# A change to a kernel

A Trainium2 kernel in raw Bass. Each change is traced through the code before it is run; then its result is given, and at the end why.

## The inputs

From the reference program:

~~~python
kernel_name = 'mk_xattn_ffn_d4_seqx_r8_e5c9c8'
~~~

The reference program's inputs, by name, type and shape:

~~~text
x: float32 [8, 128, 256]
ctx_1024: float32 [8, 128, 128]
fside_BxSx2_0: float32 [8, 128, 2]
mask_BxS2_bf1: bool [8, 128]
L0_xattn_Wq: float32 [256, 256]
L0_xattn_Wkv: float32 [128, 512]
L0_xattn_Wout: float32 [256, 256]
L0_xattn_bout: float32 [256]
L0_ffn_w_router: float32 [256, 16]
L0_ffn_we1: float32 [16, 256, 128]
L0_ffn_we3: float32 [16, 256, 128]
L0_ffn_we2: float32 [16, 128, 256]
L0_ffn_ws1: float32 [256, 512]
L0_ffn_ws3: float32 [256, 512]
L0_ffn_ws2: float32 [512, 256]
L1_xattn_Wq: float32 [256, 2048]
L1_xattn_Wk: float32 [128, 1024]
L1_xattn_Wv: float32 [128, 1024]
L1_xattn_Wo: float32 [2048, 256]
L1_ffn_gate_w: float32 [1024, 256]
L1_ffn_up_w: float32 [1024, 256]
L1_ffn_down_w: float32 [256, 1024]
L2_xattn_Wq: float32 [256, 256]
L2_xattn_Wkv: float32 [128, 512]
L2_xattn_Wout: float32 [256, 256]
L2_xattn_bout: float32 [256]
L2_ffn_w_gate: float32 [1024, 256]
L2_ffn_w_up: float32 [1024, 256]
L2_ffn_w_down: float32 [256, 1024]
L3_xattn_Wq: float32 [256, 256]
L3_xattn_Wkv: float32 [128, 512]
L3_xattn_Wout: float32 [256, 256]
L3_xattn_bout: float32 [256]
L3_ffn_gate_w: float32 [16, 256]
L3_ffn_W1: float32 [16, 176, 256]
L3_ffn_W2: float32 [16, 256, 176]
L3_ffn_W3: float32 [16, 176, 256]
L3_ffn_Ws1: float32 [352, 256]
L3_ffn_Ws2: float32 [256, 352]
L3_ffn_Ws3: float32 [352, 256]
~~~

## The kernel

This version passes the check below. Parts that the changes do not touch are left out, as marked.

~~~python
from contextlib import ExitStack
import concourse.bass as bass
from concourse import mybir
F32 = mybir.dt.float32
F32R = mybir.dt.float32r
I32 = mybir.dt.int32
U8 = mybir.dt.uint8
ALU = mybir.AluOpType
ACT = mybir.ActivationFunctionType
AX_X = mybir.AxisListType.X
P = 128
B, S, D = 8, 128, 256
T = B * S
H = T // 2
KC = D // P
NT = H // P
# ... lines 17 to 22 left out
RW = 2304
# ... lines 24 to 36 left out
FFN_MX = [False, True, False, False]
# ... lines 38 to 44 left out
def build(nc, x_t, ctx_t, pos_rows, mask_row, mask_col, rope_w, rope_b, router_w, ffn_w0, ffn_w1,
          ffn_w2, ffn_w3, gqa_w, cols, ident_in, tri_in, out, n_phases=8):
    ffn_w = [ffn_w0, ffn_w1, ffn_w2, ffn_w3]
    PHASES = [("rope", 0), ("ffn", 0), ("gqa", 0), ("ffn", 1), ("rope", 1), ("ffn", 2), ("rope", 2),
              ("ffn", 3)][:n_phases]
    with ExitStack() as ctx:
        def sb(name, shape, dt=F32):
            return ctx.enter_context(nc.sbuf_tensor(name, shape, dt))
        def sem(name):
            return ctx.enter_context(nc.semaphore(name))
        def f32(ap):
            return ap.bitcast(F32)
        PS = ctx.enter_context(nc.psum_tensor("PS", [P, 8, 512], F32))
        cw_tab = {f: nc.dram_tensor(f"cw_tab{f}", [E, T], F32, kind="Internal").ap() for f in (0, 3)}
        turned = nc.dram_tensor("turned", [8, P, 2, H], F32, kind="Internal").ap()
        X = sb("X", [P, KC, T])
        h_hi_t = sb("h_hi_t", [P, KC, T], F32R)
        h_lo_t = sb("h_lo_t", [P, KC, T], F32R)
        h_tok = sb("h_tok", [P, 2 * NT, D])
        ctx_hi = sb("ctx_hi", [P, T], F32R)
        ctx_lo = sb("ctx_lo", [P, T], F32R)
        cos_t = sb("cos_t", [P, T])
        sin_t = sb("sin_t", [P, T])
        ident = sb("ident", [P, P])
        tri = sb("tri", [P, E, E])
        col = sb("col", [P, 28])
        turn_t = sb("turn_t", [P, 2, B, HD])
        turns = sb("turns", [P, 2, B, HD])
        pos8 = sb("pos8", [P, B, HD])
        bias_o = sb("bias_o", [P, 3, KC])
        wr_raw = sb("wr_raw", [P, 2, KC, E])
        wr_hi = sb("wr_hi", [P, 2, KC, E], F32R)
        wr_lo = sb("wr_lo", [P, 2, KC, E], F32R)
        st6 = sb("st6", [P, NT, 6])
# ... lines 79 to 84 stand in the diff
        ctx_raw = h_tok[:, 0:4, :].rearrange("p a b -> p (a b)")
        RSZ = 8 * T + 4 * 1024 + 2 * RW
        FSZ = 25984
        AR = sb("AR", [P, RSZ], F32R)
        AF = sb("AF", [P, FSZ])
        def carve(arena):
            at = [0]
# ... lines 92 to 99 left out
        rw_hi_t, rw_lo_t = r(RW), r(RW)
# ... lines 101 to 105 left out
        rw_raw = f(RW)
# ... lines 107 to 166 left out
        qw_a = f(2 * FW).rearrange("p (s n) -> p s n", s=2)
        qw_b = f(2 * FW).rearrange("p (s n) -> p s n", s=2)
        qw_s = f(2 * 3 * 32).rearrange("p (s i n) -> p s i n", s=2, i=3)
        qw = AF[:, FSZ - 8 * FW:FSZ].rearrange("p (c n) -> p c n", c=8)
        s_const, s_late, s_ctx = sem("s_const"), sem("s_late"), sem("s_ctx")
        s_x = [sem("s_x0"), sem("s_x1")]
        s_tab, s_cos = sem("s_tab"), sem("s_cos")
# ... lines 174 to 181 stand in the diff
        v_one, v_mm, v_ev = sem("v_one"), sem("v_mm"), sem("v_ev")
        rp_mm, rp_mul, rp_add, rp_hi, rp_klo, rp_qlo = (
            sem(n) for n in ("rp_mm", "rp_mul", "rp_add", "rp_hi", "rp_klo", "rp_qlo"))
        rp_wr, k_in, q_in = ([sem(f"{n}{i}") for i in range(2)] for n in ("rp_wr", "k_in", "q_in"))
        k_one, km, lg_mm, at_mx, mt_mm, mt_ok, st_mm, at_exp, at_av = (
            sem(n) for n in ("k_one", "km", "lg_mm", "at_mx", "mt_mm", "mt_ok", "st_mm", "at_exp", "at_av"))
        o_ev, o_bk, o_rc, a_ok, at_z, a_hi, a_lo, op_mm = (
            sem(n) for n in ("o_ev", "o_bk", "o_rc", "a_ok", "at_z", "a_hi", "a_lo", "op_mm"))
        w13_in, w2_in = [sem("w13_in0"), sem("w13_in1")], [sem("w2_in0"), sem("w2_in1")]
        cw_in = [sem("cw_in0"), sem("cw_in1")]
        w13_hi, w13_lo, w2_hi, w2_lo = (sem(n) for n in ("w13_hi", "w13_lo", "w2_hi", "w2_lo"))
        ab, sil, gm, g_cw, g_q, g_hi, g_lo, o_mm = (
            sem(n) for n in ("ab", "sil", "gm", "g_cw", "g_q", "g_hi", "g_lo", "o_mm"))
        r_pr, r_ev = sem("r_pr"), sem("r_ev")
        r_mm, r_sub, r_act, cw_ok, cw_turn, cw_row, cw_wr, cw_one = (
            sem(n) for n in ("r_mm", "r_sub", "r_act", "cw_ok", "cw_turn", "cw_row", "cw_wr", "cw_one"))
        q_step = sem("q_step")
        qw_ld, qw_1, qw_f, qw_2, qw_r, qw_ok = (
            [sem("qw_ld0"), sem("qw_ld1")], *(sem(n) for n in ("qw_1", "qw_f", "qw_2", "qw_r", "qw_ok")))
        qw_t = sem("qw_t")
        qg_f, qg_2, qg_r = sem("qg_f"), sem("qg_2"), sem("qg_r")
        lw_in = [sem("lw_in0"), sem("lw_in1")]
        lw_hi, lw_lo, lo_hi, lo_lo = (sem(n) for n in ("lw_hi", "lw_lo", "lo_hi", "lo_lo"))
        l_ctx, lq_mm, lq_ev, lk_mm, lk_ev, lv_mm, lv_ev = (
            sem(n) for n in ("l_ctx", "lq_mm", "lq_ev", "lk_mm", "lk_ev", "lv_mm", "lv_ev"))
        l_lg, l_add, l_max, l_sub, l_exp, l_sum, l_rcp, l_nrm, l_T, l_pT, l_av, l_ohi, l_olo, l_out = (
            sem(n) for n in ("l_lg", "l_add", "l_max", "l_sub", "l_exp", "l_sum", "l_rcp", "l_nrm", "l_T",
                             "l_pT", "l_av", "l_ohi", "l_olo", "l_out"))
        l_mk = sem("l_mk")
        s_out = sem("s_out")
# ... lines 212 to 214 left out
        def wait_x(eng, p, u):
            if p == 0:
                eng.wait_ge(s_x[u], 16)
            else:
                eng.wait_ge(x_out, 2 * (p - 1) + u + 1)
# ... lines 220 to 248 left out
        def quant_blocks(dve, step, src, ta, tb, s):
# ... lines 250 to 253 left out
            step(dve.tensor_scalar(sc, am, 1.0 / 448.0, 1e-30, ALU.mult, ALU.max))
            step(dve.reciprocal(rc, sc))
            blocks, over = scaled(ta, s[:, 2])
            step(dve.tensor_tensor(blocks, src.rearrange("p (n c) -> p n c", c=32), over, ALU.mult))
            step(dve.tensor_scalar(tb.bitcast(I32), ta.bitcast(I32), 0x7F800000, None, ALU.bitwise_and))
            return dve.tensor_scalar(tb, tb, 2.0 ** -6, FP8_ROUND, ALU.max, ALU.mult)
        def quant_front(dve, step, src, ta, tb, s):
# ... lines 261 to 265 left out
            step(dve.tensor_scalar(sc, am, 1.0 / 448.0, 1e-30, ALU.mult, ALU.max))
            step(dve.reciprocal(rc, sc))
            blocks, over = scaled(ta, s[:, 2])
            step(dve.tensor_tensor(blocks, blocks, over, ALU.mult))
            step(dve.tensor_scalar(tb.bitcast(I32), ta.bitcast(I32), 0x7F800000, None, ALU.bitwise_and))
            return dve.tensor_scalar(tb, tb, 2.0 ** -6, FP8_ROUND, ALU.max, ALU.mult)
        def quant_round(eng, step, ta, tb, s):
            step(eng.tensor_tensor(ta, ta, tb, ALU.add))
            step(eng.tensor_tensor(ta, ta, tb, ALU.subtract))
            blocks, over = scaled(ta, s[:, 1])
            return eng.tensor_tensor(blocks, blocks, over, ALU.mult)
# ... lines 277 to 283 left out
        def _(sp):
            sp.dma_start(ident[:], ident_in).then_inc(s_const, 16)
            sp.dma_start(col[:], cols).then_inc(s_const, 16)
            sp.dma_start(pos8[:], pos_rows.rearrange("b p d -> p b d")).then_inc(s_const, 16)
            sp.dma_start(ctx_raw, ctx_t).then_inc(s_ctx, 16)
            sp.dma_start(rw_raw[:, 4 * D:7 * D], rope_w[0][:, 4 * D:7 * D]).then_inc(rw_in0, 16)
            for u in range(2):
                sp.dma_start(X[:, :, half(u)], x_t.rearrange("(k p) t -> p k t", p=P)[:, :, half(u)]
                             ).then_inc(s_x[u], 16)
            sp.dma_start(rw_raw[:, 0:4 * D], rope_w[0][:, 0:4 * D]).then_inc(rw_in, 16)
            sp.dma_start(rw_raw[:, 7 * D:RW], rope_w[0][:, 7 * D:RW]).then_inc(rw_in, 16)
            sp.dma_start(bias_o[:], rope_b.rearrange("l p k -> p l k")).then_inc(s_late, 16)
# ... lines 296 to 305 stand in the diff
                    sp.dma_start(turned[t], f32(rot[:, t % 4])).then_inc(rp_wr[t % 2], 16)
                def read(t):
                    side, u, m = rot_place(t)
                    dst, arrived, parts = (K_all, k_in, (0, 0, 1)) if side == "k" else (f32(q_aug), q_in, (0, 1, 0))
                    sp.wait_ge(rp_wr[t % 2], 16 * (4 * a + t // 2 + 1))
                    for s, part in enumerate(parts):
                        sp.dma_start(dst[32 * s:32 * s + 32, GL * m:GL * m + GL, half(u)],
# ... lines 313 to 330 left out
            def ffn_loads(fi, p):
                n, cb = FFN_CHUNKS[fi], CHUNK_BASE[fi] - (8 if fi > 1 else 0)
                routed, rb = FFN_ROUTED[fi], ROUTED_BASE.get(fi)
                sp.wait_ge(x_out, 2 * p)
# ... lines 335 to 343 left out
                def cw_load(c):
# ... lines 345 to 351 left out
                    if len(spans) == 1:
                        lo, hi, e = spans[0]
                        spans = [(lo, (lo + hi) // 2, e), ((lo + hi) // 2, hi, e)]
                    if c - c0 >= 2:
                        sp.wait_ge(g_cw, 2 * (rb + c - c0) - 2)
                    for lo, hi, e in spans:
                        sp.dma_start(cw_t[lo:hi, c % 2, :],
# ... lines 359 to 364 stand in the diff
                        w_load(c, c % 2, False)
                    sp.wait_ge(cw_row, k + 1)
                    sp.dma_start(cw_tab[fi], r_lgT[0:E, :]).then_inc(cw_wr, 16)
                    sp.wait_ge(cw_wr, 16 * (k + 1))
                    for c in range(c0, 4):
                        cw_load(c)
                    for c in range(4, n):
# ... lines 372 to 380 left out
            def gqa_loads(p):
                sp.wait_ge(x_out, 2 * p)
# ... lines 383 to 395 left out
            for p, (kind, i) in enumerate(PHASES):
                if kind == "rope":
                    rope_moves(i, p)
                elif kind == "ffn" and not FFN_MX[i]:
                    ffn_loads(i, p)
                elif kind == "gqa":
                    gqa_loads(p)
            for u in range(2):
                sp.wait_ge(x_out, 2 * (len(PHASES) - 1) + u + 1)
                sp.dma_start(out.rearrange("(k p) t -> p k t", p=P)[:, :, half(u)],
                             X[:, :, half(u)]).then_inc(s_out, 16)
            sp.wait_ge(s_out, 32)
        @block.gpsimd
# ... lines 409 to 417 stand in the diff
                def add(t):
                    pool.wait_ge(rp_mul, 8 * a + t + 1)
                    pool.tensor_tensor(rot_a[t % 4], rot_a[t % 4], rot_b[t % 4],
                                       ALU.add).then_inc(rp_add, 1)
                def rest(t):
                    pool.wait_ge(rp_hi, 8 * a + t + 1)
                    pool.tensor_tensor(rot[:, t % 4, 1, :], rot_a[t % 4], f32(rot[:, t % 4, 0, :]),
                                       ALU.subtract).then_inc(rp_klo, 1)
                def masked(w):
# ... lines 427 to 432 left out
                    pool.tensor_tensor(k_msk[0:96, w % 4],
                                       K_all[0:96, GL * c + 2 * v:GL * c + 2 * v + 2, b * S:b * S + S]
                                       .unsqueeze(2).to_broadcast(shape),
                                       col[0:96, 2:6].unsqueeze(1).unsqueeze(3).to_broadcast(shape),
                                       ALU.mult).then_inc(km, 1)
# ... lines 438 to 443 left out
                add(4)
                rest(4)
                masked(UNITS * a)
                masked(UNITS * a + 1)
                add(5)
                rest(5)
                for i in range(2, UNITS):
# ... lines 451 to 459 stand in the diff
                    pool.tensor_tensor(w_lo_t[:, s, part], src, f32(w_hi_t[:, s, part]),
                                       ALU.subtract).then_inc(lo, 1)
                def route(c, s, i, u):
                    if u == 0:
                        pool.wait_ge(cw_in[s], 32 * (rb // 2 + i - WEIGHED_FROM[fi] // 2 + 1))
                    pool.wait_ge(gm, 2 * (cb + c) + u + 1)
                    pool.tensor_tensor(g_t[:, u, :], g_t[:, u, :], cw_t[:, s, half(u)],
                                       ALU.mult).then_inc(g_cw, 1)
# ... lines 468 to 475 left out
                def rounded(c, u):
                    m = 2 * c + u
                    ta, tb = q_sets[c % 2]
                    pool.wait_ge(qg_f, m + 1)
                    quant_round(pool, chain(pool, qg_2, 2 * m), ta[:, u, :], tb[:, u, :],
                                qs_by[:, 2 * (c % 2) + u]).then_inc(qg_r, 1)
                split(0, 0, slice(0, 2 * D), w13_hi, w13_lo)
# ... lines 483 to 488 stand in the diff
                        rounded(c, 0)
                        rounded(c, 1)
                    return
                if fi == 3:
                    pool.memset(cw_t[0:96, 0, :], 1.0).then_inc(cw_one, 1)
# ... lines 494 to 499 stand in the diff
                    chunk(2 * i + 1, 1, i, False, routed)
                for c in tail:
                    chunk(c, c % 2, c // 2, c == n - 1, routed)
            def gqa():
                def split(g, s, part, hi, lo):
                    pool.wait_ge(hi, g + 1)
                    pool.tensor_tensor(l_lo_t[:, s, part], l_raw[:, s, part], f32(l_hi_t[:, s, part]),
                                       ALU.subtract).then_inc(lo, 1)
# ... lines 508 to 511 left out
                def norm(g):
                    for u in range(2):
                        pool.wait_ge(l_rcp, 2 * g + u + 1)
                        v = ls_t[:, u].rearrange("p b h k -> p (b h) k")
                        pool.tensor_tensor(v, v, l_rc[:, u, :].unsqueeze(2).to_broadcast([P, 8, S]),
                                           ALU.mult).then_inc(l_nrm, 1)
# ... lines 518 to 533 left out
                head(0, 0, first=True)
                head(1, 1)
                with pool.Fori(1, 3) as i:
                    head(2 * i, 0)
                    head(2 * i + 1, 1)
                head(6, 0, qkv=False)
                head(7, 1, qkv=False, o=False)
            for p, (kind, i) in enumerate(PHASES):
# ... lines 542 to 548 stand in the diff
        def _(act):
            act.wait_ge(s_ctx, 16)
            act.activation(ctx_hi[:], ctx_raw, ACT.Copy).then_inc(s_act0, 1)
            act.wait_ge(s_ang, 7)
            act.activation(turn_t[:], turn_t[:], ACT.Sin).then_inc(s_sin, 1)
            act.wait_ge(s_sin, 1)
            act.activation(by_head[:, 0], turn_t[:, 0].unsqueeze(2).to_broadcast([P, B, P // HD, HD]),
                           ACT.Copy).then_inc(s_sin, 1)
            act.wait_ge(rw_in0, 16)
            act.activation(rw_hi_t[:, 4 * D:7 * D], rw_raw[:, 4 * D:7 * D], ACT.Copy).then_inc(rw_hi, 1)
            for x, table in enumerate((cos_t, sin_t)):
# ... lines 560 to 571 stand in the diff
                    act.activation(exp_seed[:], col[:, 6:7], ACT.Silu)
                for u in range(2):
                    n = 2 * p + u
                    act.wait_ge(ln_hT, n + 1)
                    src = PS[:, 4 + 2 * u:6 + 2 * u, :]
                    act.activation(h_hi_t[:, :, half(u)], src, ACT.Copy).then_inc(h_hi, 1)
                    if then:
                        then(u)
            def rope(a, p):
                def own_heads(n):
                    act.activation(k_msk[96:100, n], col[96:100, 8:12].unsqueeze(1).unsqueeze(3)
# ... lines 583 to 588 left out
                def root(u):
                    act.wait_ge(ln_mv, 2 * p + u + 1)
                    act.activation(sd[:, NT * u:NT * u + NT], mv[:, NT * u:NT * u + NT, 1], ACT.Sqrt,
                                   bias=col[:, 6:7]).then_inc(ln_sd, 1)
                def normed_hi(u):
                    act.wait_ge(ln_hT, 2 * p + u + 1)
                    act.activation(h_hi_t[:, :, half(u)], PS[:, 4 + 2 * u:6 + 2 * u, :], ACT.Copy).then_inc(h_hi, 1)
                root(0)
                own_heads(0)
                own_heads(1)
                if p == 0:
# ... lines 600 to 605 stand in the diff
                root(1)
                act.activation(exp_seed[:], col[:, 6:7], ACT.Exp)
# ... lines 608 to 613 stand in the diff
                rot_hi(5)
                act.wait_ge(v_mm, a + 1)
                for n in range(4):
                    act.activation(v_heads[:, 2 * n:2 * n + 2, :, 0:8].rearrange("p b h d -> p (b h) d"),
                                   PS[:, 4 + n, :].rearrange("p (h d) -> p h d", d=HD),
                                   ACT.Copy).then_inc(v_ev, 1)
                if p == 0:
# ... lines 621 to 629 left out
                def probs(w, g):
# ... lines 631 to 633 left out
                    act.activation(pT[:, w % 2, 4 * g:4 * g + 4].rearrange("p h t -> p (h t)"), PS[:, 2 + g, :],
                                   ACT.Exp, scale=HD ** -0.5).then_inc(at_exp, 1)
# ... lines 636 to 645 left out
                for i in range(UNITS + 1):
                    w, n = w0 + i, n0 + i // 2
                    if i % 2 == 0 and i >= 6:
                        attn_hi(n - 3)
                    if i >= 1:
                        max_row(w - 1)
                    if i % 2 == 1 and i >= 3:
                        o_copy(n - 1)
                    for g in range(2):
                        if i >= 1:
# ... lines 656 to 661 stand in the diff
            def next_rope_hi(p):
                if p + 1 < len(PHASES) and PHASES[p + 1][0] == "rope":
                    act.wait_ge(rw_in, 16 * (PHASES[p + 1][1] + 2))
                    act.activation(rw_hi_t, rw_raw, ACT.Copy).then_inc(rw_hi, 1)
            def ffn(fi, p):
                n, cb = FFN_CHUNKS[fi], CHUNK_BASE[fi]
                lb = cb - (8 if fi > 1 else 0)
                routed, mx = FFN_ROUTED[fi], FFN_MX[fi]
# ... lines 670 to 704 left out
                act.wait_ge(x_out, 2 * p)
                layernorm(p, mx, meanwhile=lambda: w13_split(0, 0, 0, True))
                if routed:
                    act.wait_ge(r_pr, 1 if fi == 0 else 2)
                    act.activation(r_lgT[0:E, :], PS[0:E, 0:2, :].rearrange("p a b -> p (a b)"),
                                   ACT.Copy).then_inc(r_ev, 1)
                    if fi == 0:
                        act.wait_ge(r_sub, 1)
                        act.activation(r_ex, r_lg, ACT.Exp).then_inc(r_act, 1)
                    else:
                        act.wait_ge(r_mm, 2)
# ... lines 716 to 721 stand in the diff
                        if c:
                            g_split(c - 1, 0, c == 1)
                        if c + 1 < n:
                            w13_split(c + 1, (c + 1) % 2, 0, c == 0)
# ... lines 726 to 732 stand in the diff
                w13_split(1, 1, 0, True)
                silu(0, 0)
                w2_split(0, 0, 0, True)
                silu(0, 1)
                g_split(0, 0, True)
                def chunk(c, s, i, first, last):
                    if not last:
                        w13_split(c + 1, 1 - s, i + s, False)
                    silu(c, 0)
                    g_split(c - 1, 1, first)
                    w2_split(c, s, i, first)
                    silu(c, 1)
                    g_split(c, 0, False)
                for c in range(1, peeled(fi)):
                    if routed and c == 2:
                        act.wait_ge(cw_turn, 1 if fi == 0 else 2)
# ... lines 749 to 762 stand in the diff
                def split_qk(g, s, i):
                    act.wait_ge(lw_in[s], 16 * (i + 1))
                    if g is not None:
                        act.wait_ge(lk_mm, 2 * g - 2)
                        act.wait_ge(lv_mm, g - 1)
                    act.activation(lv_w[:, s, :], l_raw[:, s, LK:LQ], ACT.Copy)
                    act.activation(l_hi_t[:, s, 0:LK], l_raw[:, s, 0:LK], ACT.Copy).then_inc(lw_hi, 1)
# ... lines 770 to 782 left out
                def head(g, s, i, first=False, qkv=True, o=True):
                    for u in range(2):
                        act.wait_ge(l_sub, 2 * g + u + 1)
                        v = ls_t[:, u].rearrange("p b h k -> p (b h k)")
                        act.activation(v, v, ACT.Exp, scale=D2 ** -0.5).then_inc(l_exp, 1)
# ... lines 788 to 812 left out
                q_copy(0, 0)
                q_copy(0, 1)
                k_copy(0)
                head(0, 0, 0, first=True)
                head(1, 1, 0)
                with act.Fori(1, 3) as i:
                    head(2 * i, 0, i)
# ... lines 820 to 825 stand in the diff
                elif kind == "ffn":
                    ffn(i, p)
                else:
                    gqa(p)
        @block.tensor
        def _(pe):
            pe.wait_ge(s_const, 3 * 16)
# ... lines 833 to 838 left out
            def ln_forward(p, halves=range(2)):
                for u in halves:
                    wait_x(pe, p, u)
                    for t in range(NT):
                        for k in range(KC):
                            tr = pe.transpose(PS[:, 4 + 2 * u + t // 2, (t % 2) * D + k * P:(t % 2) * D + k * P + P],
                                              X[:, k, u * H + t * P:u * H + t * P + P], ident[:])
                    tr.then_inc(ln_xT, 1)
# ... lines 847 to 852 stand in the diff
                                              h_tok[:, NT * u + t, k * P:k * P + P], ident[:])
                    tr.then_inc(ln_hT, 1)
            def mx_back(p):
                for u, made in enumerate((h_rd, h_q)):
                    pe.wait_ge(made, 1)
                    for t in range(NT):
                        for k in range(KC):
                            tr = pe.transpose(PS[:, 4 + 2 * u + k, t * P:t * P + P],
                                              hq_tmp[u][0][:, t * D + k * P:t * D + k * P + P], ident[:])
                    tr.then_inc(ln_hT, 1)
            def rope(a, p):
                def w(off, n):
                    return rw_hi_t[:, off:off + n], rw_lo_t[:, off:off + n]
# ... lines 866 to 886 left out
                if p == 0:
                    pe.wait_ge(s_dve0, 1)
                    pe.wait_ge(rw_lo, 1)
# ... lines 890 to 892 left out
                    ln_forward(p)
                else:
                    ln_forward(p)
                    pe.wait_ge(rw_lo, a + 2)
# ... lines 897 to 899 left out
                pe.wait_ge(rw_lo, a + 2)
# ... lines 901 to 990 left out
                        pe.wait_ge(rp_mul, 8 * (a + 1))
                pe.wait_ge(at_mx, UNITS * (a + 1))
                pe.wait_ge(a_lo, n0 + 8)
                project(0, 0)
                weigh(w0 + UNITS - 1)
                pe.wait_ge(at_exp, 2 * UNITS * (a + 1))
                project(0, 1)
# ... lines 998 to 1003 stand in the diff
                    project(1, m)
            def mx_chunks(n, cb, p):
                def w_both(v, s, k):
                    return v[:, s, 0:2 * D].rearrange("p (x k f) -> p k x f", x=2, k=KC)[:, k]
                def ab_tok(c, u):
                    s = c % 2
                    if u == 0:
# ... lines 1011 to 1046 left out
                            ab_tok(c, u)
                    for u in range(2):
                        if c >= 1:
                            g_turn(c - 1, u)
                        if c >= 2:
                            down(c - 2, u)
                for u in range(2):
# ... lines 1054 to 1060 stand in the diff
                    return
                ln_back(p)
                if FFN_ROUTED[fi]:
                    ri = 0 if fi == 0 else 1
                    if fi == 0:
                        pe.wait_ge(s_act0, 2)
                        pe.wait_ge(s_dve0, 2)
# ... lines 1068 to 1126 left out
            def gqa(p):
                ln_forward(p)
# ... lines 1129 to 1209 left out
            for p, (kind, i) in enumerate(PHASES):
                if kind == "rope":
                    rope(i, p)
                elif kind == "ffn":
                    ffn(i, p)
# ... lines 1215 to 1217 left out
        def _(dve):
# ... lines 1219 to 1229 left out
            turn_step(dve.tensor_tensor(turn_t[:, 1], pos8[:], col[:, 12:20].unsqueeze(1).to_broadcast([P, B, HD]),
                                        ALU.mult))
            turn_step(dve.tensor_scalar(turn_t[:, 0], turn_t[:, 1], 1.5707963267948966, None, ALU.add))
            turn_step(dve.tensor_scalar(turns[:], turn_t[:], TWO_PI_INV, ROUND, ALU.mult, ALU.add))
            turn_step(dve.tensor_scalar(turns[:], turns[:], ROUND, None, ALU.subtract))
            turn_step(dve.scalar_tensor_tensor(turn_t[:], turns[:], -PI_HI, turn_t[:], ALU.mult, ALU.add))
            turn_step(dve.scalar_tensor_tensor(turn_t[:], turns[:], -PI_LO, turn_t[:], ALU.mult, ALU.add))
            turn_step(dve.tensor_scalar(turn_t[:], turn_t[:], 3.1415925, -3.1415925, ALU.min, ALU.max))
            dve.wait_ge(s_sin, 1)
            turn_step(dve.tensor_tensor(
                by_head[:, 1], turn_t[:, 1].unsqueeze(2).to_broadcast([P, B, P // HD, HD]),
                col[:, 20:28].unsqueeze(1).unsqueeze(1).to_broadcast([P, B, P // HD, HD]), ALU.mult))
            dve.wait_ge(s_act0, 1)
            dve.tensor_tensor(ctx_lo[:], ctx_raw, f32(ctx_hi[:]), ALU.subtract).then_inc(s_dve0, 1)
# ... lines 1244 to 1249 stand in the diff
                    dve.tensor_tensor(h_lo_t[:, :, half(u)], PS[:, 4 + 2 * u:6 + 2 * u, :],
                                      f32(h_hi_t[:, :, half(u)]), ALU.subtract).then_inc(h_lo, 1)
                    if then:
# ... lines 1253 to 1270 stand in the diff
                                              mv[:, j, 0:1], rstd[:, j:j + 1], ALU.subtract, ALU.mult)
# ... lines 1272 to 1277 stand in the diff
                    between()
                if mx:
                    normed_lo(0)
                    dve.wait_ge(h_fr, 2)
                    quant_round(dve, link, *hq_tmp[1], qs[:, 1]).then_inc(h_q, 1)
                    normed_lo(1)
                else:
                    normed_lo(0)
                    normed_lo(1)
            def rope(a, p):
                def rot_mul(t):
                    u, bank = rot_place(t)[1], (2 * (t % 2) if t < 6 else 5)
                    dve.wait_ge(rp_mm, 8 * a + t + 1)
                    if t >= 4:
                        low, n = low_parts(t - 4)
                        dve.wait_ge(low, 4 * a + n)
                    dve.tensor_tensor(rot_a[t % 4], PS[:, bank, :], cos_t[:, half(u)], ALU.mult)
                    dve.tensor_tensor(rot_b[t % 4], PS[:, bank + 1, :], sin_t[:, half(u)],
                                      ALU.mult).then_inc(rp_mul, 1)
                def rot_rest(t):
# ... lines 1298 to 1319 stand in the diff
                                              mv[:, j, 0:1], rstd[:, j:j + 1], ALU.subtract, ALU.mult)
                    s.then_inc(ln_h, 1)
                def normed_lo(u):
                    dve.wait_ge(h_hi, 2 * p + u + 1)
                    dve.tensor_tensor(h_lo_t[:, :, half(u)], PS[:, 4 + 2 * u:6 + 2 * u, :],
                                      f32(h_hi_t[:, :, half(u)]), ALU.subtract).then_inc(h_lo, 1)
                if p == 0:
# ... lines 1327 to 1333 stand in the diff
                    dve.tensor_tensor(rw_lo_t[:, 7 * D:RW], rw_raw[:, 7 * D:RW], f32(rw_hi_t[:, 7 * D:RW]),
                                      ALU.subtract).then_inc(rw_lo, 1)
                else:
                    rot_mul(0)
                norm(0)
# ... lines 1339 to 1345 stand in the diff
                norm(1)
                rot_rest(3)
                rot_mul(4)
                normed_lo(1)
                rot_mul(5)
                if p == 0:
                    dve.wait_ge(s_act0, 2)
                    dve.tensor_tensor(wr_lo[:], wr_raw[:], f32(wr_hi[:]), ALU.subtract).then_inc(s_dve0, 1)
# ... lines 1354 to 1360 left out
                def o_norm(n):
# ... lines 1362 to 1366 left out
                    dve.tensor_tensor(a_tok[:, n % 2, :].rearrange("p (h d) -> p h d", d=8), o[:, :, 0:8],
                                      o_rcp[:, n % 2, :].unsqueeze(2).to_broadcast([P, 16, 8]),
                                      ALU.mult).then_inc(a_ok, 1)
                def attn_lo(n):
                    b, c = n % 16 // 2, n % 2
                    dve.wait_ge(a_hi, n + 1)
                    dve.tensor_tensor(h_lo_t[:, c, b * S:b * S + S], PS[:, 6, 0:P],
                                      f32(h_hi_t[:, c, b * S:b * S + S]), ALU.subtract).then_inc(a_lo, 1)
                def residual(u):
# ... lines 1376 to 1379 left out
                    s.then_inc(x_out, 1)
# ... lines 1381 to 1386 left out
                    if i % 2 == 0 and i >= 4:
                        o_norm(n0 + i // 2 - 2)
                    if i in (0, 2):
                        rot_mul(6 + i // 2)
                    if i in (4, 6):
                        rot_rest(4 + i // 2)
                residual(0)
# ... lines 1394 to 1399 stand in the diff
                gt = cmp_a[:, 0:2 * NT * e * e].rearrange("p (n i j) -> p n i j", i=e, j=e)
                link(dve.tensor_tensor(gt, vals.unsqueeze(2).to_broadcast(shape), vals.unsqueeze(3).to_broadcast(shape),
                                       ALU.is_gt))
            def largest(vals):
                for n in range(2 * NT):
                    i = dve.max(r_top[:, n, :], vals[:, n, :])
                link(i)
# ... lines 1407 to 1416 left out
            def earlier(e):
                shape = [P, 2 * NT, e, e]
                eq = cmp_b[:, 0:2 * NT * e * e].rearrange("p (n i j) -> p n i j", i=e, j=e)
                link(dve.tensor_tensor(eq, eq, tri[:, 0:e, 0:e].unsqueeze(1).to_broadcast(shape), ALU.mult))
# ... lines 1421 to 1427 left out
            def route_scores(fi):
                logits = PS[:, 2, 0:2 * NT * E].rearrange("p (n e) -> p n e", e=E)
                dve.wait_ge(r_mm, 1 if fi == 0 else 2)
                if fi == 0:
                    link(dve.tensor_reduce(r_s, logits, AX_X, ALU.max))
                    dve.tensor_tensor(r_lg, logits, r_s.unsqueeze(2).to_broadcast([P, 2 * NT, E]),
                                      ALU.subtract).then_inc(r_sub, 1)
# ... lines 1435 to 1444 left out
                link(dve.tensor_tensor(groups[1], groups[0], r_gs.unsqueeze(3).to_broadcast([P, 2 * NT, 4, 4]),
                                       ALU.mult))
                return r_m
            def route_sums():
                link(dve.scalar_tensor_tensor(r_m, r_sel, 0.0, r_ex, ALU.is_lt, ALU.mult))
                link(dve.tensor_reduce(r_s, r_m, AX_X, ALU.add))
            def route_weights(fi):
                link(dve.reciprocal(r_r, r_s))
                link(dve.tensor_scalar(r_r, r_r, TOPK / (TOPK + 1.0) if fi == 0 else 1.0, None, ALU.mult))
                dve.tensor_tensor(r_m, r_m, r_r.unsqueeze(2).to_broadcast([P, 2 * NT, E]),
                                  ALU.mult).then_inc(cw_ok, 1)
            def ffn(fi, p):
                n, cb = FFN_CHUNKS[fi], CHUNK_BASE[fi]
                routed, mx = FFN_ROUTED[fi], FFN_MX[fi]
                def gate(c, u, free):
# ... lines 1460 to 1464 left out
                    if fi == 0 and isinstance(c, int) and not weighed(fi, c):
                        dve.scalar_tensor_tensor(dst[:, u, :], sil_t[:, u, :], SHARED_SCALE[fi], PS[:, 5 + 2 * u, :],
                                                 ALU.mult, ALU.mult).then_inc(gm, 1)
                    else:
                        dve.tensor_tensor(dst[:, u, :], sil_t[:, u, :], PS[:, 5 + 2 * u, :], ALU.mult).then_inc(gm, 1)
                def gate_tok(c, u):
# ... lines 1471 to 1473 left out
                    dve.tensor_tensor(q_sets[c % 2][1][:, u, :].rearrange("p (j f) -> p j f", f=P),
                                      sil_t[:, u, :].rearrange("p (j f) -> p j f", f=P), by_token(u)[:, :, 1, :],
                                      ALU.mult).then_inc(gm, 1)
# ... lines 1477 to 1483 left out
                def w2_rest(c):
                    dve.wait_ge(w2_hi, cb + c + 1)
                    dve.tensor_tensor(w_lo_t[:, c % 2, 2 * D:FW], qw[:, c, 2 * D:FW], f32(w_hi_t[:, c % 2, 2 * D:FW]),
                                      ALU.subtract).then_inc(w2_lo, 1)
                def g_rest(c, u):
                    dve.wait_ge(g_hi, 2 * (cb + c) + u + 1)
                    dve.tensor_tensor(g_lo_t[:, u, :], PS[:, 4 + 2 * u, :] if mx else g_t[:, u, :], f32(g_hi_t[:, u, :]),
                                      ALU.subtract).then_inc(g_lo, 1)
# ... lines 1492 to 1536 left out
                for u in range(2):
# ... lines 1538 to 1540 left out
                    s.then_inc(x_out, 1)
            def gqa(p):
                layernorm(p, False)
                dve.wait_ge(l_mk, 16)
                link(dve.tensor_scalar(mbias.rearrange("p b k -> p (b k)"), mask8, MASKED, -MASKED,
                                       ALU.mult, ALU.add))
# ... lines 1547 to 1557 left out
                def v_masked(g, s):
                    dve.wait_ge(lv_mm, g + 1)
                    dve.tensor_tensor(lv_t[:, s], PS[:, 6:8, :].rearrange("p a (b d) -> p (a b) d", d=D2),
                                      mcol[:].unsqueeze(2).to_broadcast([P, B, D2]), ALU.mult).then_inc(lv_ev, 1)
                def head(g, s, i, first=False, last=False):
# ... lines 1563 to 1568 left out
                    for u in range(2):
# ... lines 1570 to 1574 left out
                        dve.tensor_tensor(v, v, l_mx[:, u, :].unsqueeze(2).to_broadcast([P, 8, S]),
                                          ALU.subtract).then_inc(l_sub, 1)
# ... lines 1577 to 1588 left out
                    for u in range(2):
                        dve.wait_ge(l_ohi, 2 * g + u + 1)
                        dve.tensor_tensor(
# ... lines 1592 to 1594 left out
                            ALU.subtract).then_inc(l_olo, 1)
# ... lines 1596 to 1604 left out
                for u in range(2):
# ... lines 1606 to 1608 left out
                    s.then_inc(x_out, 1)
            for p, (kind, i) in enumerate(PHASES):
                if kind == "rope":
                    rope(i, p)
                elif kind == "ffn":
                    ffn(i, p)
                else:
                    gqa(p)
def laid_out(i):
# ... lines 1618 to 1631 left out
    rope = []
    for l in (0, 2, 3):
        q, kv, o = n[f"L{l}_xattn_Wq"], n[f"L{l}_xattn_Wkv"], n[f"L{l}_xattn_Wout"]
        rope.append(np.concatenate([chunks(q).reshape(P, -1), chunks(q[:, swap]).reshape(P, -1), kv[:, :D],
# ... lines 1636 to 1661 left out
    return dict(
        x_t=n["x"].reshape(T, D).T, ctx_t=n["ctx_1024"].reshape(T, P).T,
        pos_rows=n["fside_BxSx2_0"][:, :, d // 4], mask_row=mask.reshape(1, T), mask_col=mask.T,
        rope_w=np.stack(rope), rope_b=np.stack([n[f"L{l}_xattn_bout"].reshape(KC, P).T for l in (0, 2, 3)]),
# ... lines 1666 to 1680 left out
~~~

## The check

Each version is built for the chip and then run in the instruction-level simulator with its race detector on. The run must end, and the outputs must be finite and agree with the reference within bounds. A version can fail by a data race, a semaphore race, a deadlock, NaN or inf, wrong values, a read of memory that it has not written, or a refusal by the build. The simulator fills memory that was never written with NaN and refuses most reads of bytes that still belong to an earlier tile.

## Change 1, to the kernel above

~~~diff
--- before.py
+++ after.py
@@ -79,6 +79,7 @@
         mv = sb("mv", [P, 2 * NT, 2])
         sd = sb("sd", [P, 2 * NT])
         rstd = sb("rstd", [P, 2 * NT])
+        shift = sb("shift", [P, 2 * NT])
         mcol8 = sb("mcol8", [P, B], U8)
         mcol = sb("mcol", [P, B])
         exp_seed = sb("exp_seed", [P, 1])
@@ -174,8 +175,8 @@
         s_act0, s_dve0 = sem("s_act0"), sem("s_dve0")
         s_sin, s_ang = sem("s_sin"), sem("s_ang")
         x_out = sem("x_out")
-        ln_xT, ln_st, ln_mv, ln_sd, ln_rs, ln_h, ln_hT = (
-            sem(n) for n in ("ln_xT", "ln_st", "ln_mv", "ln_sd", "ln_rs", "ln_h", "ln_hT"))
+        ln_xT, ln_st, ln_mv, ln_sd, ln_rs, ln_sh, ln_h, ln_h2, ln_hT = (
+            sem(n) for n in ("ln_xT", "ln_st", "ln_mv", "ln_sd", "ln_rs", "ln_sh", "ln_h", "ln_h2", "ln_hT"))
         h_fr, h_2, h_rd = sem("h_fr"), sem("h_2"), sem("h_rd")
         h_q, h_hi, h_lo = sem("h_q"), sem("h_hi"), sem("h_lo")
         rw_in, rw_in0, rw_hi, rw_lo = sem("rw_in"), sem("rw_in0"), sem("rw_hi"), sem("rw_lo")
@@ -296,10 +297,13 @@
             sp.dma_start(wr_raw[:], router_w.rearrange("l p k e -> p l k e")).then_inc(s_late, 16)
             sp.dma_start(mcol8[:], mask_col).then_inc(s_late, 16)
             sp.dma_start(tri[:], tri_in.rearrange("p (i j) -> p i j", i=E)).then_inc(s_late, 16)
+            def rope_weights(p):
+                if p < len(PHASES) and PHASES[p][0] == "rope":
+                    sp.wait_ge(x_out, 2 * (p - 1))
+                    sp.dma_start(rw_raw, rope_w[PHASES[p][1]]).then_inc(rw_in, 16)
             def rope_moves(a, p):
-                if p > 0:
-                    sp.wait_ge(x_out, 2 * (p - 1))
-                    sp.dma_start(rw_raw, rope_w[a]).then_inc(rw_in, 16)
+                if p > 0 and FFN_MX[PHASES[p - 1][1]]:
+                    rope_weights(p)
                 def write(t):
                     low, n = low_parts(t)
                     sp.wait_ge(low, 4 * a + n)
@@ -359,6 +363,7 @@
                                      cw_tab[fi][e:e + 1, :].to_broadcast([hi - lo, T])).then_inc(cw_in[c % 2], 16)
                 for c in range(2):
                     w_load(c, c, True)
+                rope_weights(p + 1)
                 if routed:
                     k, c0 = (0 if fi == 0 else 1), WEIGHED_FROM[fi]
                     for c in range(2, 4):
@@ -409,9 +414,6 @@
         def _(pool):
             def rope(a, p):
                 if a > 0:
-                    pool.wait_ge(rw_hi, a + 2)
-                    pool.tensor_tensor(rw_lo_t, rw_raw, f32(rw_hi_t), ALU.subtract).then_inc(rw_lo, 1)
-                if a > 0:
                     pool.wait_ge(x_out, 2 * p)
                 pool.memset(v9[:, B * HEADS * 9:], 0.0)
                 pool.memset(v_heads[:, :, :, 8:9], 1.0).then_inc(v_one, 1)
@@ -451,9 +453,13 @@
                     masked(UNITS * a + i)
                     if i in (3, 5):
                         add(6 + i // 5)
-            def ffn(fi):
+            def ffn(fi, p):
                 n, cb = FFN_CHUNKS[fi], CHUNK_BASE[fi]
                 routed, rb = FFN_ROUTED[fi], ROUTED_BASE.get(fi)
+                def next_rope_lo():
+                    if p + 1 < len(PHASES) and PHASES[p + 1][0] == "rope":
+                        pool.wait_ge(rw_hi, PHASES[p + 1][1] + 2)
+                        pool.tensor_tensor(rw_lo_t, rw_raw, f32(rw_hi_t), ALU.subtract).then_inc(rw_lo, 1)
                 def split(c, s, part, hi, lo):
                     pool.wait_ge(hi, cb + c + 1)
                     src = qw[:, c, part] if FFN_MX[fi] else w_raw[:, s, part]
@@ -483,6 +489,7 @@
                 if FFN_MX[fi]:
                     pool.wait_ge(h_fr, 1)
                     quant_round(pool, chain(pool, h_2), *hq_tmp[0], qs[:, 0]).then_inc(h_rd, 1)
+                    next_rope_lo()
                     for c in range(n):
                         if c + 1 < n:
                             split(c + 1, (c + 1) % 2, slice(0, 2 * D), w13_hi, w13_lo)
@@ -494,6 +501,7 @@
                     pool.wait_ge(cw_one, 1)
                 for c in range(peeled(fi)):
                     chunk(c, c % 2, c // 2, False, weighed(fi, c))
+                next_rope_lo()
                 loop_end, tail = pairs(n)
                 with pool.Fori(peeled(fi) // 2, loop_end) as i:
                     chunk(2 * i, 0, i, False, routed)
@@ -542,7 +550,7 @@
                 if kind == "rope":
                     rope(i, p)
                 elif kind == "ffn":
-                    ffn(i)
+                    ffn(i, p)
                 else:
                     gqa()
         @block.scalar
@@ -560,12 +568,20 @@
                 act.wait_ge(s_tab, x + 1)
                 act.activation(table[:], PS[:, 2 * x:2 * x + 2, :].rearrange("p a b -> p (a b)"),
                                ACT.Copy).then_inc(s_cos, 1)
+            def normed(p, u):
+                act.wait_ge(ln_sh, 2 * p + u + 1)
+                for t in range(2, NT):
+                    j = NT * u + t
+                    i = act.activation(h_tok[:, j, :], PS[:, 4 + 2 * u + t // 2, (t % 2) * D:(t % 2) * D + D],
+                                       ACT.Identity, bias=shift[:, j:j + 1], scale=rstd[:, j:j + 1])
+                i.then_inc(ln_h2, 1)
             def layernorm(p, mx, meanwhile=None, then=None):
                 for u in range(2):
                     n = 2 * p + u
                     act.wait_ge(ln_mv, n + 1)
                     act.activation(sd[:, NT * u:NT * u + NT], mv[:, NT * u:NT * u + NT, 1], ACT.Sqrt,
                                    bias=col[:, 6:7]).then_inc(ln_sd, 1)
+                    normed(p, u)
                     if u == 0 and meanwhile:
                         meanwhile()
                 if mx:
@@ -600,6 +616,7 @@
                     act.wait_ge(rw_in, 32)
                     act.activation(rw_hi_t[:, 0:4 * D], rw_raw[:, 0:4 * D], ACT.Copy)
                     act.activation(rw_hi_t[:, 7 * D:RW], rw_raw[:, 7 * D:RW], ACT.Copy).then_inc(rw_hi, 1)
+                normed(p, 0)
                 rot_hi(0)
                 normed_hi(0)
                 rot_hi(1)
@@ -608,6 +625,7 @@
                 own_heads(2)
                 own_heads(3)
                 rot_hi(2)
+                normed(p, 1)
                 rot_hi(3)
                 normed_hi(1)
                 rot_hi(4)
@@ -656,6 +674,7 @@
                             probs(w - 1, g)
                     if i in (3, 5):
                         rot_hi(6 + i // 5)
+                act.activation(exp_seed[:], col[:, 6:7], ACT.Sqrt)
                 o_copy(n0 + 15)
                 attn_hi(n0 + 14)
                 attn_hi(n0 + 15)
@@ -716,6 +735,7 @@
                         act.activation(r_ex, PS[:, 2, 0:2 * NT * E].rearrange("p (n e) -> p n e", e=E),
                                        ACT.Sigmoid).then_inc(r_act, 1)
                 if mx:
+                    next_rope_hi(p)
                     for c in range(n):
                         silu(c, 0)
                         silu(c, 1)
@@ -726,7 +746,7 @@
                         if c:
                             g_split(c - 1, 1, c == 1)
                         w2_split(c, c % 2, 0, c < 2)
-                    next_rope_hi(p)
+                    act.activation(exp_seed[:], col[:, 6:7], ACT.Sqrt)
                     g_split(n - 1, 0, False)
                     g_split(n - 1, 1, False)
                     return
@@ -749,14 +769,14 @@
                         act.activation(r_lgT[0:E, :], PS[0:E, 4:6, :].rearrange("p a b -> p (a b)"),
                                        ACT.Copy).then_inc(cw_row, 1)
                     chunk(c, c % 2, c // 2, c == 1, False)
+                next_rope_hi(p)
                 loop_end, tail = pairs(n)
                 with act.Fori(peeled(fi) // 2, loop_end) as i:
                     chunk(2 * i, 0, i, False, False)
                     chunk(2 * i + 1, 1, i, False, False)
                 for c in tail:
-                    if c == n - 1:
-                        next_rope_hi(p)
                     chunk(c, c % 2, c // 2, False, c == n - 1)
+                act.activation(exp_seed[:], col[:, 6:7], ACT.Sqrt)
                 g_split(n - 1, 1, False)
             def gqa(p):
                 act.wait_ge(x_out, 2 * p)
@@ -820,6 +840,7 @@
                     head(2 * i + 1, 1, i)
                 head(6, 0, 3, qkv=False)
                 head(7, 1, 3, qkv=False, o=False)
+                act.activation(exp_seed[:], col[:, 6:7], ACT.Sqrt)
             for p, (kind, i) in enumerate(PHASES):
                 if kind == "rope":
                     rope(i, p)
@@ -847,6 +868,7 @@
             def ln_back(p, halves=range(2)):
                 for u in halves:
                     pe.wait_ge(ln_h, 2 * p + u + 1)
+                    pe.wait_ge(ln_h2, 2 * p + u + 1)
                     for t in range(NT):
                         for k in range(KC):
                             tr = pe.transpose(PS[:, 4 + 2 * u + k, t * P:t * P + P],
@@ -998,6 +1020,7 @@
                 out_turn(n0 + 14)
                 o_back(n0 + 15)
                 out_turn(n0 + 15)
+                ln_forward(p + 1, [0])
                 pe.wait_ge(a_hi, 16 * (a + 1))
                 pe.wait_ge(a_lo, 16 * (a + 1))
                 for m in range(KC):
@@ -1054,7 +1077,7 @@
                     down(n - 1, u)
             def ffn(fi, p):
                 n, cb = FFN_CHUNKS[fi], CHUNK_BASE[fi]
-                ln_forward(p)
+                ln_forward(p, [1] if PHASES[p - 1][0] == "rope" else range(2))
                 if FFN_MX[fi]:
                     mx_back(p)
                     mx_chunks(n, cb, p)
@@ -1244,6 +1267,15 @@
             dve.wait_ge(rw_hi, 1)
             dve.tensor_tensor(rw_lo_t[:, 4 * D:7 * D], rw_raw[:, 4 * D:7 * D], f32(rw_hi_t[:, 4 * D:7 * D]),
                               ALU.subtract).then_inc(rw_lo, 1)
+            def stats(p, u):
+                dve.wait_ge(ln_xT, 2 * p + u + 1)
+                for t in range(NT):
+                    s = dve.bn_stats(st6[:, t, :], PS[:, 4 + 2 * u + t // 2, (t % 2) * D:(t % 2) * D + D])
+                s.then_inc(ln_st, 1)
+                dve.wait_ge(ln_st, 2 * p + u + 1)
+                for t in range(NT):
+                    s = dve.bn_aggr(mv[:, NT * u + t, :], st6[:, t, :])
+                s.then_inc(ln_mv, 1)
             def layernorm(p, mx, between=None, then=None):
                 def normed_lo(u):
                     dve.wait_ge(h_hi, 2 * p + u + 1)
@@ -1253,18 +1285,14 @@
                         then(u)
                 for u in range(2):
                     n = 2 * p + u
-                    dve.wait_ge(ln_xT, n + 1)
-                    for t in range(NT):
-                        s = dve.bn_stats(st6[:, t, :], PS[:, 4 + 2 * u + t // 2, (t % 2) * D:(t % 2) * D + D])
-                    s.then_inc(ln_st, 1)
-                    dve.wait_ge(ln_st, n + 1)
-                    for t in range(NT):
-                        s = dve.bn_aggr(mv[:, NT * u + t, :], st6[:, t, :])
-                    s.then_inc(ln_mv, 1)
+                    if u == 1 or p == 0 or PHASES[p - 1][0] != "rope":
+                        stats(p, u)
                     dve.wait_ge(ln_sd, n + 1)
                     dve.reciprocal(rstd[:, NT * u:NT * u + NT], sd[:, NT * u:NT * u + NT]).then_inc(ln_rs, 1)
                     dve.wait_ge(ln_rs, n + 1)
-                    for t in range(NT):
+                    dve.scalar_tensor_tensor(shift[:, NT * u + 2:NT * u + NT], mv[:, NT * u + 2:NT * u + NT, 0], -1.0,
+                                             rstd[:, NT * u + 2:NT * u + NT], ALU.mult, ALU.mult).then_inc(ln_sh, 1)
+                    for t in range(2):
                         j = NT * u + t
                         s = dve.tensor_scalar(h_tok[:, j, :],
                                               PS[:, 4 + 2 * u + t // 2, (t % 2) * D:(t % 2) * D + D],
@@ -1272,6 +1300,7 @@
                     s.then_inc(ln_h, 1)
                     if mx:
                         dve.wait_ge(ln_h, n + 1)
+                        dve.wait_ge(ln_h2, n + 1)
                         quant_blocks(dve, link, h_tok[:, NT * u:NT * u + NT, :].rearrange("p t d -> p (t d)"),
                                      *hq_tmp[u], qs[:, u]).then_inc(h_fr, 1)
                 if between:
@@ -1298,22 +1327,14 @@
                     dve.wait_ge(rp_hi, 8 * a + t + 1)
                     dve.tensor_tensor(rot[:, t % 4, 1, :], rot_a[t % 4], f32(rot[:, t % 4, 0, :]),
                                       ALU.subtract).then_inc(rp_qlo, 1)
-                def stats(u):
-                    n = 2 * p + u
-                    dve.wait_ge(ln_xT, n + 1)
-                    for t in range(NT):
-                        s = dve.bn_stats(st6[:, t, :], PS[:, 4 + 2 * u + t // 2, (t % 2) * D:(t % 2) * D + D])
-                    s.then_inc(ln_st, 1)
-                    dve.wait_ge(ln_st, n + 1)
-                    for t in range(NT):
-                        s = dve.bn_aggr(mv[:, NT * u + t, :], st6[:, t, :])
-                    s.then_inc(ln_mv, 1)
                 def norm(u):
                     n = 2 * p + u
                     dve.wait_ge(ln_sd, n + 1)
                     dve.reciprocal(rstd[:, NT * u:NT * u + NT], sd[:, NT * u:NT * u + NT]).then_inc(ln_rs, 1)
                     dve.wait_ge(ln_rs, n + 1)
-                    for t in range(NT):
+                    dve.scalar_tensor_tensor(shift[:, NT * u + 2:NT * u + NT], mv[:, NT * u + 2:NT * u + NT, 0], -1.0,
+                                             rstd[:, NT * u + 2:NT * u + NT], ALU.mult, ALU.mult).then_inc(ln_sh, 1)
+                    for t in range(2):
                         j = NT * u + t
                         s = dve.tensor_scalar(h_tok[:, j, :],
                                               PS[:, 4 + 2 * u + t // 2, (t % 2) * D:(t % 2) * D + D],
@@ -1327,7 +1348,7 @@
                     dve.wait_ge(s_cos, 2)
                     rot_mul(0)
                     rot_mul(1)
-                stats(0)
+                stats(p, 0)
                 if p == 0:
                     dve.wait_ge(rw_hi, 2)
                     dve.tensor_tensor(rw_lo_t[:, 0:4 * D], rw_raw[:, 0:4 * D], f32(rw_hi_t[:, 0:4 * D]), ALU.subtract)
@@ -1339,7 +1360,7 @@
                 if p > 0:
                     rot_mul(1)
                 normed_lo(0)
-                stats(1)
+                stats(p, 1)
                 rot_mul(2)
                 rot_mul(3)
                 rot_rest(2)
@@ -1394,6 +1415,7 @@
                 attn_lo(n0 + 14)
                 o_norm(n0 + 15)
                 attn_lo(n0 + 15)
+                stats(p + 1, 0)
                 residual(1)
             def above(vals, e):
                 shape = [P, 2 * NT, e, e]
~~~

### Trace

**Step 1. Hunks in order.**
- Allocation: `shift` [P, 8] fp32, 32 bytes per partition; new semaphores `ln_sh`, `ln_h2`.
- SP: the `rw_raw` load becomes `rope_weights(p)`. It is called in `ffn_loads` for p + 1, and in `rope_moves` only after an MX ffn.
- Pool: the `rw_lo_t` subtract moves from rope start into the preceding ffn (`next_rope_lo`); `ffn(i, p)`.
- ACT: `normed(p, u)` writes `h_tok` tiles t = 2, 3 from PSUM bank 5 + 2u. It is called in `layernorm` and twice in rope. `next_rope_hi` moves earlier. Sqrt seeds go into `exp_seed`.
- PE: `ln_back` also waits `ln_h2`; rope ends with `ln_forward(p + 1, [0])` into banks 4 and 5; ffn after rope does only half 1.
- DVE: shared `stats(p, u)`; `shift` computed; `tensor_scalar` only for t = 0, 1; MX waits `ln_h2`; rope ends with `stats(p + 1, 0)` before `residual(1)`.

**Step 2. Space.** E is taken as 16 from the 4-by-4 groups, and HD as 8 from the `d=8` head views. X, h_hi, h_lo and h_tok take 32768 bytes; ctx, cos and sin take 16384. ident 512, tri 1024, col 112, turn_t, turns and pos8 1280, bias_o 24, wr 768 and st6 96 give 3816. AR is (8192 + 4096 + 4608)·4 = 67584 and AF is 103936. With mv, sd, rstd, mcol8, mcol and exp_seed (172) the sum is 224660, and `shift` makes it 224692. The Trainium skill's SBUF page gives 229376 active bytes. The version before already stands above the 208 KiB figure and builds, so the full 16 KiB carveout is evidently not charged here. 32 bytes fit. The printed semaphores number about 130, and two more stay under the 256 on the core, of which some are reserved.

**Step 3. Is `shift` right?** H = 512, NT = 4. For u = 0 it covers columns 2:4, as mean · −1 · rstd. `Identity` gives rstd·x + shift = (x − mean)·rstd, equal to the DVE's form. `rstd` is fenced by `dve.wait_ge(ln_rs, n + 1)`. `mv` was written before `ln_mv`, which ACT waited on before giving `ln_sd`. ACT waits `ln_sh`, so both of its pointer operands are written, and both are fp32 [P, 1] in SBUF, which ACTIVATE takes.

**Step 4. Do ACT and DVE meet in a bank?** For u = 0 the DVE reads t = 0, 1 in bank 4 and ACT reads t = 2, 3 in bank 5. For u = 1 the banks are 6 and 7. `bn_stats` over banks 4 and 5 precedes `ln_sh`. While ACT is in bank 5, the DVE goes to stats(1) in banks 6 and 7, or in rope to `rot_mul(1)` in banks 2 and 3. `normed_lo(0)` touches bank 5 only after `h_hi`, which ACT gives after `normed`. After `norm(1)` come `rot_rest(3)` and `rot_mul(4)` in banks 0 and 1. PE overwrites bank 5 in `ln_back` only after `ln_h2`. `mx_back` lacks that wait, but h_rd and h_q follow `quant_blocks`, which waits both. No collision is found.

**Step 5. Reuse of h_tok.** At p = 0, tiles 2 and 3 are also `ctx_raw`. Its DVE reader gives `s_dve0`, PE waits that before `ln_forward`, and the `ln_xT`, stats, `ln_sh` chain stands before ACT's write. In later phases the prior `ln_back` reads precede the new `ln_xT` on PE.

**Step 6. Rope order, deadlock?** ACT: root(0), normed(0), rot_hi(0), normed_hi(0), rot_hi(1), root(1), rot_hi(2), normed(1), rot_hi(3). DVE: stats(0), norm(0), normed_lo(0), stats(1), rot_mul(2), rot_mul(3), rot_rest(2), norm(1). At p = 0, `norm(0)` needs rw_hi 2, which ACT issues before `normed(p, 0)`. `norm(1)` needs rp_hi 3 through `rot_rest(2)`, and rot_hi(2) is before `normed(p, 1)`. PE's wait on ln_h2 needs nothing that ln_h did not already need. There is no cycle.

**Step 7. Early LayerNorm at rope end, p = 0.** ln_xT: the rope gives 1 and 2, `ln_forward(1, [0])` gives 3, and ffn's [1] gives 4. DVE's `stats(1, 0)` waits 3, layernorm skips u = 0, and stats(1, 1) waits 4. ln_st and ln_mv run 3, 4 likewise. At p = 3 the predecessor is gqa, so both PE and DVE do both halves; rope p = 4 calls its own stats for both. At p = 5 and 7 the pattern of p = 1 repeats.
PE waits x_out ≥ 2p + 1, given by `residual(0)`, whose project(0, ·) is already issued. DVE's `attn_lo(15)` needs out_turn(15), also issued before. PE then reaches project(1, m), and `residual(1)` follows. X half 0 is read and half 1 is written: disjoint.

**Step 8. Are banks 4 and 5 free then, and kept?** Bank 6 holds the attention turn (`PS[:, 6, 0:P]`). rot t = 6, 7 used banks 5 and 6 much earlier. An o_back result would be consumed by o_norm(15) before out_turn(15), if that turn waits `a_ok`; the line is left out. The project banks are left out too. The printed waits hint at low banks: project(0, 0) follows `at_mx`, and project(0, 1) follows the last `at_exp`, whose reads are in banks 2 and 3. Nothing printed shows project(1, ·) in bank 4 or 5. This stays the least visible point.

**Step 9. Rope weights.** rw_in: 32 at p = 0, then 48, then 64. For p = 4, SP calls from `rope_moves` because `FFN_MX[1]` is true. It waits x_out 6, the end of gqa, and ACT in MX waits 48. SP sits after gqa_loads, so this arrives. For p = 6, `ffn_loads(2, 5)` calls it at x_out 10; ACT waits 64 after its peeled chunks. For p = 8 the length test stops it. rope2 is not loaded twice, as `FFN_MX[2]` is false.
rw_hi becomes 3, then 4; Pool waits 1 + 2 and 2 + 2. PE waits rw_lo a + 2 = 3 and 4, given once each. The old readers of rw_raw, rw_hi_t and rw_lo_t finish before the x_out that SP and ACT wait on.

**Step 10. Can Pool block ACT?** In MX, Pool waits rw_hi before its chunks, while ACT's copy comes before its own chunks and needs only the DMA. In ffn 2, Pool waits after the peeled chunks; ACT reaches `next_rope_hi` after the same chunks, which use w13_lo, w2_lo and g products of those chunks. No use of later Pool work is printed.

**Step 11. Overlap of the earlier writes with ffn buffers?** The carving is partly left out. RSZ has a separate term `2 * RW`. Formerly rw_hi_t was written before the last ffn chunk, and rw_lo_t without waiting for x_out 2p, so both were already live beside ffn buffers. ffn 2 is not routed (tables exist for 0 and 3), so no early routing scratch is involved.

**Step 12. Seeds.** `exp_seed` is written only by ACT, and its value is not read in printed lines; Sqrt takes `col[:, 6:7]`, the same operand used as the bias of the variance root.

**Step 13. Weighing.** No printed line fails. The riskiest new access is PE's early transposes into banks 4 and 5 at rope end, fenced by `wait_x` and by the preceding out_turn; its remaining doubt is the unseen project bank. The forecast is a pass.

Verdict before the run: it passes the check (chance of passing: 82 in 100).

### Result

The version passed the check. It also gave the right result on a Trainium2 chip.

## Why change 1 passed

A near version failed with a data race:

~~~text
RaceCondition: Single-core race (core 0)
READ(h_tok) without proper synchronization with prior op WRITE(h_tok) which is Activation instruction #426, but this READ is only synchronized with Activation instructions through #425.
Prior Instruction I-2213 : ACT Activation wait:S[ln_sh]>=7 out=[dt.float32@h_tok_set+512:[[2048, 128], [1, 256]]] in=[dt.float32@PS_set+2560:[[4096, 128], [1, 256]], dt.float32@shift_set+2:[[8, 128], [1, 1]], dt.float32@rstd_set+2:[[8, 128], [1, 1]], 0] func=ActivationFunctionType.Identity 
[cut]
~~~

From that version to this one:

~~~diff
--- before.py
+++ after.py
@@ -1301,4 +1301,5 @@
                     if mx:
                         dve.wait_ge(ln_h, n + 1)
+                        dve.wait_ge(ln_h2, n + 1)
                         quant_blocks(dve, link, h_tok[:, NT * u:NT * u + NT, :].rearrange("p t d -> p (t d)"),
                                      *hq_tmp[u], qs[:, u]).then_inc(h_fr, 1)
~~~

The change splits each half's normalised tiles between two engines. DVE keeps `for t in range(2):` and signals `ln_h`; ACT's `normed` writes t = 2 and 3 and signals `ln_h2`. Every reader of all four tiles now needs both counts. `ln_back` gets `pe.wait_ge(ln_h2, 2 * p + u + 1)`. In the MX layer the reader is `quant_blocks` on DVE, and it is kept right by `dve.wait_ge(ln_h2, n + 1)`.

The near version lacks only that line. Its message names the ACT Identity write waiting `ln_sh` >= 7, which is 2·3 + 0 + 1, so p = 3 and u = 0, the MX ffn. The output offset `h_tok` + 512 with `shift` + 2 is j = 2, the first tile ACT took over. The reader is cut from the message; it is likely the first read of `h_tok` in `quant_blocks`, which had only `ln_h`. Before the change DVE wrote all four tiles, so `ln_h` alone covered them.

The rule, from the message, is that a read must be synchronised with the write it consumes. The skill's overview agrees that engines are ordered only by semaphores. The banks hold too: in the non-MX layers DVE's remaining tiles lie in bank 4 + 2u and ACT's in bank 5 + 2u.

The trace in hindsight. The forecast was right. Step 4 reached the deciding wait, with "`quant_blocks`, which waits both", but used it only for PSUM bank 5. For later phases Step 5 named only the `ln_back` reads of `h_tok`, so the read by `quant_blocks`, the one that the near version raced on, was never tested as such.

Step 11 is false in "Formerly rw_hi_t was written before the last ffn chunk": that holds for the looped ffn; in the MX ffn `next_rope_hi(p)` stood after the chunk loop, before the final `g_split` calls. The move there is across the whole loop.

Steps 8, 10 and 11 rested on left-out lines: project banks, chunk waits, carving. The pass settles these for the simulator, and the chip run gave the right result.

To carry over. When part of a buffer's writes moves to another engine with its own semaphore, list every reader of the whole buffer, the special-case branch on a third path included, and check that each waits on both counts, itself or through a signal that follows such waits.
